# A change to a kernel

A Trainium2 kernel in raw Bass. Each change is traced through the code before it is run; then its result is given, and at the end why.

## The inputs

From the reference program:

~~~python
kernel_name = 'mk_conv_seq_d2_conv_nchw256_8c8d96'
~~~

The reference program's inputs, by name, type and shape:

~~~text
x: float32 [4, 256, 64, 64]
L0_conv_w1: float32 [128, 256, 7, 7]
L0_conv_b1: float32 [128]
L0_conv_w2: float32 [49, 128, 1, 1]
L0_conv_b2: float32 [49]
L1_conv_w1: float32 [64, 256, 1, 1]
L1_conv_g1: float32 [64]
L1_conv_b1: float32 [64]
L1_conv_w2: float32 [64, 64, 3, 3]
L1_conv_g2: float32 [64]
L1_conv_b2: float32 [64]
L1_conv_w3: float32 [256, 64, 1, 1]
L1_conv_g3: float32 [256]
L1_conv_b3: float32 [256]
~~~

## The kernel

This version passes the check below. Parts that the changes do not touch are left out, as marked.

~~~python
from contextlib import ExitStack
import numpy as np
import concourse.bass as bass
from concourse import mybir
F32 = mybir.dt.float32
F32R = mybir.dt.float32r
ALU = mybir.AluOpType
ACT = mybir.ActivationFunctionType
AX_X = mybir.AxisListType.X
P = 128
B, C, H, W = 4, 256, 64, 64
CB = C // P
# ... lines 13 to 16 left out
SH, SW = H // 2, W // 2
SPX = SH * SW
HALF = SPX // 2
HR = SH // 2
PAD = K // 2
NT = SH // 4
MID1 = 64
STEPS = 4 * B
# ... lines 25 to 27 left out
PAIRS = 2 * B
XC = W + 2 * PAD + 2
XLEN = SH * XC + 6
# ... lines 31 to 47 left out
WHOLE_AT = [n + 1 for n, t in enumerate(SUMS[3] + SUMS[6]) if t[0] == WHOLE]
# ... lines 49 to 51 left out
CHUNKS = len(ORDER)
NCHUNK = PAIRS * CHUNKS
# ... lines 54 to 59 left out
DRAIN = STEPS - LAG
PXB = 12 * SW
TSTRIDE = PXB + 4
PXSTRIDE = 2 * NT * TSTRIDE - 4
# ... lines 64 to 67 left out
TILES = [[t for t in range(NT) if window(h, t)[0] < window(h, t)[1]] for h in range(2)]
# ... lines 69 to 79 left out
def build(nc, x, w1, b1, w2, b2, v1, g1, c1, v2, g2, c2, v3, g3, c3, out):
    bands = nc.dram_tensor("bands", (BANDS,), F32, kind="Internal").ap()
    x1_dram = nc.dram_tensor("x1_dram", (STEPS, CB, P, SPX), F32, kind="Internal").ap()
    y1_dram = nc.dram_tensor("y1_dram", (STEPS, MID1, SPX), F32, kind="Internal").ap()
    top = ExitStack()
    with top:
        def sem(name):
            return top.enter_context(nc.semaphore(name))
        def sb(stack, name, shape, dt=F32):
            return stack.enter_context(nc.sbuf_tensor(name, shape, dt))
        ps = top.enter_context(nc.psum_tensor("ps", [P, 8, 512], F32))
        psR = [ps[:, 0, :], ps[:, 1, :]]
        psXT, psB, psU = ps[:, 5, :], ps[:, 6, :], ps[:, 7, :]
        psW = [ps[:, 3, :], ps[:, 4, :], ps[:, 7, :], ps[:, 6, :]]
        ident = sb(top, "ident", [P, P])
        gavg = sb(top, "gavg", [P, P])
        stats1 = sb(top, "stats1", [MID1, 2 * STEPS, 6])
        bn = sb(top, "bn", [P, 8])
        l0 = ExitStack()
        w_hi = sb(l0, "w_hi", [P, CB, NW, NF], F32R)
# ... lines 100 to 105 stand in the diff
        v1pack = sb(l0r, "v1pack", [P, CB, P], F32R)
        bias = sb(l0r, "bias", [P, BANK])
        wide = sb(l0r, "wide", [P, 4, 4, K * SW])
        up = sb(l0r, "up", [P, 4, 3 * KP])
        dn = sb(l0r, "dn", [P, 4, 3 * KP])
        edge = sb(l0r, "edge", [P, 8])
        inside = sb(l0r, "inside", [P, 4, K])
        smx = sb(l0r, "smx", [P, 3, 16])
        w2T = sb(l0r, "w2T", [P, KP])
        l0a = ExitStack()
        w1raw = sb(l0a, "w1raw", [P, CB, P, KK])
        wf = sb(l0a, "wf", [P, K, NF])
        wpart = sb(l0a, "wpart", [P, 2, NF])
        wsum = sb(l0a, "wsum", [P, 3, NF])
        w2raw = sb(l0a, "w2raw", [KK, P])
        v1raw = sb(l0a, "v1raw", [MID1, C])
# ... lines 122 to 126 left out
        l0a.close()
        l0b = ExitStack()
# ... lines 129 to 141 left out
        raw = sb(l0b, "raw", [P, NT, PXB])
        l0b.close()
        l0r.close()
        l0.close()
        l1 = ExitStack()
# ... lines 147 to 157 left out
        l0d = ExitStack()
        xq2 = sb(l0d, "xq2", [P, 4, CB, 8, W])
        xT2_hi = sb(l0d, "xT2_hi", [P, NT, C], F32R)
        xT2_lo = sb(l0d, "xT2_lo", [P, NT, C], F32R)
        band2_hi = sb(l0d, "band2_hi", [P, NT, WIN, SW], F32R)
        band2_lo = sb(l0d, "band2_lo", [P, NT, WIN, SW], F32R)
# ... lines 164 to 167 left out
        l0d.close()
        h2s = ExitStack()
# ... lines 170 to 172 left out
        h2s.close()
        h1_hi = sb(l1, "h1_hi", [P, B, 2, SH + 1, SW + 2], F32R)
        h1_lo = sb(l1, "h1_lo", [P, B, 2, SH + 1, SW + 2], F32R)
        x1in = sb(l1, "x1in", [P, X1_SLOTS, 4, SPX])
        l1.close()
        outs = [y[:, 4 * k:4 * k + 4, :].rearrange("p i e -> p (i e)").rearrange("p (r c) -> p r c", c=W) for k in range(2)]
        zeroed, consts, masked = sem("zeroed"), sem("consts"), sem("masked")
        small_loaded, bn_loaded, w1_loaded = sem("small_loaded"), sem("bn_loaded"), [sem("w1_loaded0"), sem("w1_loaded1")]
        bands_zero, edge_done = sem("bands_zero"), sem("edge_done")
        prep_pe, prep_dve = sem("prep_pe"), sem("prep_dve")
        weff_done, whi_done, wf_done, wlo_done = sem("weff_done"), sem("whi_done"), sem("wf_done"), sem("wlo_done")
        v1_hi_done, v1_lo_done = sem("v1_hi_done"), sem("v1_lo_done")
        wmade, wsum_hi_done, wsum_lo_done = sem("wmade"), sem("wsum_hi_done"), sem("wsum_lo_done")
        x_loaded = [sem(f"x_loaded{i}") for i in range(XBUFS)]
        pads_done, a_done, b_done, c_done = sem("pads_done"), sem("a_done"), sem("b_done"), sem("c_done")
        sig_dve, sig_pool, sig_step = sem("sig_dve"), sem("sig_pool"), sem("sig_step")
        sig_hi_done, sig_lo_done, chunk_done = sem("sig_hi_done"), sem("sig_lo_done"), sem("chunk_done")
        comb_done, spilled, add_done = sem("comb_done"), sem("spilled"), sem("add_done")
        max_done, sub_done, exp_done = sem("max_done"), sem("sub_done"), sem("exp_done")
        norm_done, probs_done = sem("norm_done"), sem("probs_done")
        scattered, raw_loaded = sem("scattered"), [sem("raw_loaded0"), sem("raw_loaded1")]
        bt_done, band_hi_done, band_lo_done = sem("bt_done"), sem("band_hi_done"), sem("band_lo_done")
        xq_loaded = [sem("xq_loaded0"), sem("xq_loaded1")]
        xq2_loaded = [sem(f"xq2_loaded{i}") for i in range(4)]
        xt_done, xT_hi_done, xT_lo_done = sem("xt_done"), sem("xT_hi_done"), sem("xT_lo_done")
        unit_done, x1_hi_done, x1_done, x1_lo_done = sem("unit_done"), sem("x1_hi_done"), sem("x1_done"), sem("x1_lo_done")
        y_done, yhalf_done, y1_done = sem("y_done"), sem("yhalf_done"), sem("y1_done")
        y1_stat = sem("y1_stat")
        x1_stored, y1_stored = [sem("x1_stored0"), sem("x1_stored1")], [sem("y1_stored0"), sem("y1_stored1")]
        v_loaded = sem("v_loaded")
        y_loaded, borders, corners, vt_done, v_hi_done, v_lo_done = sem("y_loaded"), sem("borders"), sem("corners"), sem("vt_done"), sem("v_hi_done"), sem("v_lo_done")
        bn_dve, bn_pe, bn_act = sem("bn_dve"), sem("bn_pe"), sem("bn_act")
        relu1, h1_hi_done, h1_lo_done = sem("relu1"), sem("h1_hi_done"), sem("h1_lo_done")
        relu2, h2_hi_done, h2_lo_done, h2_lo_pool = sem("relu2"), sem("h2_hi_done"), sem("h2_lo_done"), sem("h2_lo_pool")
        c2_done, c2_copied, c2_stat = sem("c2_done"), sem("c2_copied"), sem("c2_stat")
        c3_done, c3_stat = sem("c3_done"), sem("c3_stat")
        f_done, f_added, f_out = sem("f_done"), sem("f_added"), sem("f_out")
        x1_back = [sem(f"x1_back{k}") for k in range(X1_SLOTS)]
        out_stored = [sem("out_stored0"), sem("out_stored1")]
        block = top.enter_context(nc.Block())
        def schedule(q):
            conv = q // 2 if q < 2 * PAIRS else None
            first = SLOTS * q
            image = q - LAG if 0 <= q - LAG < STEPS else None
            tail = q - LAG - 1 if 0 <= q - LAG - 1 < STEPS else None
            coming = q - LAG + 1 if 0 <= q - LAG + 1 < STEPS else None
            soft = q // 2 - 1 if q % 2 == 0 and 0 <= q // 2 - 1 < PAIRS else None
# ... lines 220 to 225 left out
        def every_fourth(flat, t):
            return flat[:, 2 * t:2 * t + 8 * SH * JN - 6].rearrange("p (m b) -> p m b", b=2)[:, ::4, :]
# ... lines 228 to 235 left out
        def last_unit(t):
            return max(i for i, (h, tt) in enumerate(UNITS) if tt == t)
        def band_cols(t):
            return (P if t == 0 else SW), (2 * P if t == NT - 1 else 3 * P - SW)
# ... lines 240 to 246 left out
        def wait_slot(eng, g, t):
            if g >= DRAIN:
                if g > DRAIN:
                    eng.wait_ge(unit_done, len(UNITS) * (g - 1) + last_unit(t) + 1)
                else:
                    eng.wait_ge(chunk_done, NCHUNK)
            elif t >= 4:
                eng.wait_ge(unit_done, len(UNITS) * g + last_unit(t - 4) + 1)
            elif g:
# ... lines 256 to 258 left out
                return band2_hi[:, t, :, :], band2_lo[:, t, :, :]
            return band_hi[:, t % 4, :, :], band_lo[:, t % 4, :, :]
        def xT_pair(g, pt):
            if g >= DRAIN:
                return xT2_hi[:, 2 * pt:2 * pt + 2, :], xT2_lo[:, 2 * pt:2 * pt + 2, :]
            at = (NT * g + 2 * pt) % XT_SLOTS
            return xT_hi[:, at:at + 2, :], xT_lo[:, at:at + 2, :]
        def wait_xT(eng, g, pt):
            if g >= DRAIN:
                if g > DRAIN:
                    eng.wait_ge(unit_done, len(UNITS) * (g - 1) + last_unit(2 * pt + 1) + 1)
                else:
                    eng.wait_ge(chunk_done, NCHUNK)
                return
            before = NT * g + 2 * pt + 1 - XT_SLOTS
            if before >= 0:
# ... lines 275 to 280 stand in the diff
            return [ps[:, 0, :], ps[:, 1, :]] if second(g, h) else [ps[:, 3, :], ps[:, 4, :]]
        def x1_of(g, h):
            return (x1_2, x1_2_hi, x1_2_lo) if second(g, h) else (x1, x1_hi, x1_lo)
        def y1_of(g):
            return y1_2 if g >= DRAIN and g % 2 else y1
        def before_half(g, h):
            if g > DRAIN:
                return 2 * g + h - 1
            return None if second(g, h) else 2 * g + h
        turns = []
        def take(kind, g, i):
            late = [t for t in turns if t[4]]
            now = (kind, g, i) == ("proj", DRAIN - 1, 1) or g >= DRAIN
            turns.append((kind, g, i, (2, 5, 6, 7)[len(late) % 4] if now else 5 + len(turns) % 3, now))
        for q in range(2 * PAIRS):
            conv, first, image, tail, coming, soft = schedule(q)
            for kind, of, i in (("band", image, 0), ("x", image, 0), ("band", image, 1), ("band", image, 2),
# ... lines 298 to 300 left out
                if of is not None:
                    take(kind, of, i)
        for g in range(DRAIN, STEPS):
            if g == DRAIN + 1:
                take("proj", g - 1, 1)
            for t in range(NT):
# ... lines 307 to 312 left out
        take("proj", STEPS - 1, 1)
        turn_of = {t[0:3]: n for n, t in enumerate(turns)}
        def turn_bank(kind, g, i):
            return ps[:, turns[turn_of[kind, g, i]][3], :]
        def take_bank(eng, kind, g, i):
            n = turn_of[kind, g, i]
            held = [t for t in turns[0:n] if t[3] == turns[n][3]]
            if held:
                before, gb, ib = held[-1][0:3]
                if before == "band":
                    eng.wait_ge(band_lo_done, NT * gb + ib + 1)
                elif before == "x":
# ... lines 325 to 327 left out
            else:
                if g >= DRAIN - 1:
                    eng.wait_ge(comb_done, COMBOS * PAIRS)
            return turn_bank(kind, g, i)
        def h1_part(h1, i, a):
            return h1[64 * a:64 * a + 64, i // 2, i % 2, a:a + SH, 1:SW + 1]
# ... lines 334 to 349 left out
        def _(sp):
            def load_x(i):
                if i >= 2 * PAIRS:
# ... lines 353 to 357 left out
                src = x[n, cb * P:(cb + 1) * P].rearrange("p (r a) w -> p r a w", a=2)[:, :, a, :]
                sp.dma_start(xflat(i)[:, 0:SH * XC].rearrange("p (r c) -> p r c", c=XC)[:, :, 2 * PAD:2 * PAD + W], src
# ... lines 360 to 369 left out
                    for i in range(CB):
                        load_x(i)
            load_x(2)
            sp.wait_ge(zeroed, 1)
            total = BANDS
            zeros = wide.rearrange("p w r e -> p (w r e)")
            cut = P * 16 * K * SW
            sp.dma_start(bands[0:cut].rearrange("(p e) -> p e", p=P), zeros).then_inc(bands_zero, 16)
            sp.dma_start(bands[cut:total].rearrange("(p e) -> p e", p=P), zeros[:, 0:(total - cut) // P]).then_inc(bands_zero, 16)
            for g in range(2):
                for i, t in enumerate((g1, c1, g2, c2)):
                    sp.dma_start(bn[64 * g:64 * g + 64, i:i + 1], t.rearrange("(p a) -> p a", a=1)).then_inc(bn_loaded, 16)
            for i, t in enumerate((g3, c3)):
                for cb in range(CB):
                    sp.dma_start(bn[:, 4 + 2 * i + cb:5 + 2 * i + cb],
# ... lines 385 to 394 stand in the diff
                    sp.wait_ge(xt_done, 4 * (g - 1) + pt + 3)
                else:
                    sp.wait_ge(chunk_done, 1)
                n, a = g // 4, (g // 2) % 2
                for cb in range(CB):
                    src = x[n, cb * P:(cb + 1) * P].rearrange("p (r a) w -> p r a w", a=2)[:, 8 * pt:8 * pt + 8, a, :]
                    if g > DRAIN:
                        sp.dma_start(xq2[:, pt, cb, :, :], src).then_inc(xq2_loaded[pt], 16)
                    else:
                        sp.dma_start(xq[:, pt % 2, cb, :, :], src).then_inc(xq_loaded[pt % 2], 16)
            def spill(s, first):
                sp.wait_ge(comb_done, comb(s, C_ZERO - 1 if first == 1 else C_INF))
                if s:
                    sp.wait_ge(add_done, 2 * s)
                cols = slice(1, 3) if first == 1 else slice(0, 4, 3)
                sp.dma_start(up[0:P - 2, cols, :], logit[2:P, cols, 0:3 * KP]).then_inc(spilled, 16)
                sp.dma_start(dn[2:P, cols, :], logit[0:P - 2, cols, BANK - 3 * KP:BANK]).then_inc(spilled, 16)
            def scatter(s):
                sp.wait_ge(probs_done, s + 1)
                for h in range(2):
                    if s:
                        sp.wait_ge(raw_loaded[h], 16 * 2 * s)
                n = (K - 1) * SW + K
                for row in range(4):
                    dst = bass.AP(tensor=bands.tensor, offset=32 * row * PXSTRIDE + (row + 1) * SW - PAD,
                                  ap=[[TSTRIDE, P], [8 * PXSTRIDE + 1, 4], [1, n]])
# ... lines 421 to 433 stand in the diff
                if g >= STEPS - LAG:
                    sp.dma_start(y[64 * a:64 * a + 64, 2 * n + b, :], y1_of(g)[:, :, :].rearrange("m h e -> m (h e)")).then_inc(y1_stored[g % 2], 16)
                else:
                    sp.dma_start(y1_dram[g], y1[:, :, :].rearrange("m h e -> m (h e)")).then_inc(y1_stored[g % 2], 16)
            def load_y(i):
                n, a, b = i // 4, (i // 2) % 2, i % 2
                sp.wait_ge(y1_stored[i % 2], 16 * (i // 2 + 1))
                sp.dma_start(y[64 * a:64 * a + 64, 2 * n + b, :], y1_dram[i]).then_inc(y_loaded, 16)
            def half(q):
                conv, first, image, tail, coming, soft = schedule(q)
                if soft is not None:
                    spill(soft, 0)
                if image is not None:
                    load_xq(image, 2)
                if q % 2 == 1 and conv is not None:
                    load_x(2 * conv + XBUFS)
                if tail is not None:
                    store_y(tail)
                if image is not None:
                    load_xq(image, 3)
                if soft is not None:
                    scatter(soft)
                if q % 2 == 1 and conv is not None:
                    load_x(2 * conv + 1 + XBUFS)
                    spill(conv, 1)
                if coming is not None:
                    load_xq(coming, 0)
                    load_raw(coming, 0)
                if coming is not None:
                    load_xq(coming, 1)
                    load_raw(coming, 1)
            def load_v():
                sp.wait_ge(chunk_done, NCHUNK)
                sp.wait_ge(comb_done, COMBOS * PAIRS)
                for g in range(2):
                    sp.dma_start(v3raw[:, :, g, :], v3.rearrange("(b p) m x y -> p b (m x y)", p=P)).then_inc(v_loaded, 16)
                    sp.dma_start(v2raw[:, g, :], v2.rearrange("o i y x -> o (i y x)")).then_inc(v_loaded, 16)
# ... lines 471 to 490 stand in the diff
            for i in range(4, STEPS - LAG):
                load_y(i)
            store_y(DRAIN + 2)
            for h in range(2):
                sp.wait_ge(x1_stored[h], 16 * STEPS)
            def load_x1(u):
                n, cb = u // 2, u % 2
                sp.dma_start(x1in[:, u % X1_SLOTS, :, :], x1_dram[4 * n:4 * n + 4, cb].rearrange("s p e -> p s e")
                             ).then_inc(x1_back[u % X1_SLOTS], 16)
            sp.wait_ge(y1_stat, 2 * STEPS)
            for h in range(2):
                sp.wait_ge(y1_stored[h], 16 * STEPS // 2)
            for u in range(X1_SLOTS):
                load_x1(u)
            for u in range(8):
# ... lines 506 to 511 left out
        def _(pool):
# ... lines 513 to 517 left out
            for c0, c1 in ((0, 2 * PAD), (2 * PAD + W, XC)):
                pool.memset(xbuf[:, :, 0:SH * XC].rearrange("p i (r c) -> p i r c", c=XC)[:, :, :, c0:c1], 0.0).then_inc(consts, 1)
            pool.memset(xbuf[:, :, SH * XC:XLEN], 0.0).then_inc(consts, 1)
            pool.wait_ge(consts, 11)
            puts = [(ident[:, :], 1.0, 0), (gavg[:, :], 0.5, 0), (gavg[:, :], 0.5, 64), (gavg[:, :], 0.5, -64)]
            for i, (t, value, off) in enumerate(puts):
# ... lines 524 to 543 left out
            def c_of(i):
                pool.wait_ge(b_done, i + 1)
                n = SH * XC // 2
# ... lines 547 to 551 left out
            def pads(i):
                s, cb = divmod(i, 2)
                if i + XBUFS >= 2 * PAIRS:
# ... lines 555 to 557 left out
                pool.memset(xflat(i)[:, XC - 2:XC - 2 + (SH - 1) * XC].rearrange("p (r c) -> p r c", c=XC)[:, :, 0:8], 0.0).then_inc(pads_done, 1)
                pool.memset(xflat(i)[:, SH * XC - 2:XLEN], 0.0).then_inc(pads_done, 1)
# ... lines 560 to 565 left out
            def slot(k):
                if 0 < k < NCHUNK - RING + 2:
                    sig_lo(k + RING - 2)
                if 0 < k < NCHUNK - RING + 1:
                    signal(k + RING - 1)
                for i in range(2 * PAIRS):
# ... lines 572 to 577 left out
            signal(2)
            sig_lo(1)
            sig_lo(2)
            for i in range(5):
                filter_lo(i)
            c_of(0)
            for i in range(5, CB * len(WHOLES)):
                if i == 15:
                    sig_lo(3)
                    signal(4)
                filter_lo(i)
            for k in range(NCHUNK):
                slot(k)
            pool.wait_ge(chunk_done, NCHUNK)
            pool.wait_ge(sig_lo_done, NCHUNK)
            for t in (v2_hi, v2_lo, v3_hi, v3_lo):
# ... lines 594 to 611 stand in the diff
                                   ).then_inc(h2_lo_pool, 1)
        @block.scalar
        def _(act):
            def copy(dst, src):
                return act.activation(dst, src, ACT.Copy)
            act.wait_ge(prep_pe, 3)
            for kb in range(CB):
                copy(v1pack[:, kb, 0:MID1], psXT[:, kb * MID1:(kb + 1) * MID1]).then_inc(v1_hi_done, 1)
            act.wait_ge(consts, 11)
            def sig_hi(k):
                made(act, k)
                if k >= RING:
                    act.wait_ge(chunk_done, k - RING + 1)
                copy(split(k, 0), positions(whole[:, k % TBUFS, :], 0, 2)).then_inc(sig_hi_done, 1)
            def whole_hi(i):
                cb, j = divmod(i, len(WHOLES))
# ... lines 628 to 655 left out
            def x_out(g, h):
                if g > DRAIN:
                    act.wait_ge(x1_stored[h], 16 * g)
                elif h == 1 and g < DRAIN:
                    act.wait_ge(x1_stored[0], 16 * (g + 1))
                elif h == 0 and g:
                    act.wait_ge(x1_stored[1], 16 * g)
# ... lines 663 to 667 left out
                act.dma_start(x1_dram[g][:, :, h * HALF:(h + 1) * HALF].rearrange("b p e -> p b e"),
                              x1_of(g, h)[0][:, :, :]).then_inc(x1_stored[h], 16)
            def xT(g, pt):
                act.wait_ge(xt_done, 4 * g + pt + 1)
                wait_xT(act, g, pt)
                copy(xT_pair(g, pt)[0], turn_bank("x", g, pt).rearrange("p (t c) -> p t c", c=C)).then_inc(xT_hi_done, 1)
            def bandhi(g, t):
                act.wait_ge(bt_done, NT * g + t + 1)
# ... lines 676 to 678 left out
            def yhalf(g, h):
                act.wait_ge(y_done, 2 * g + h + 1)
                if g > DRAIN:
                    act.wait_ge(y1_stored[g % 2], 16 * (g // 2))
                elif 0 < g < DRAIN:
                    act.wait_ge(y1_stored[(g - 1) % 2], 16 * ((g + 1) // 2))
                copy(y1_of(g)[:, h, :], turn_bank("proj", g, h)[MID1:P, :]).then_inc(yhalf_done, 1)
            def exponentials(s):
                act.wait_ge(sub_done, s + 1)
                act.activation(probs[:, :, :, 0], smx[:, 1, :].rearrange("p (w r) -> p w r", r=4), ACT.Exp, scale=-1.0).then_inc(exp_done, 1)
                act.activation(probs[:, :, :, 1:KK], probs[:, :, :, 1:KK], ACT.Exp).then_inc(exp_done, 1)
            def half(q):
                conv, first, image, tail, coming, soft = schedule(q)
                for part in range(2 * SLOTS):
                    if part == 0 and tail is not None:
                        x_hi(tail, 1)
                        x_out(tail, 1)
                    if image is not None:
# ... lines 697 to 710 left out
                            x_out(image, 0)
                    if part == 6 and tail is not None:
                        yhalf(tail, 1)
                    if part == 6 and soft is not None:
                        exponentials(soft)
                    if part == 12 and image is not None:
                        xT(image, 3)
                    if part % 2 and conv is not None and 0 < first + part // 2 < NCHUNK - RING + 2:
                        sig_hi(first + part // 2 + RING - 2)
                if image is not None:
                    bandhi(image, 7)
                    yhalf(image, 0)
            def drain(g):
                x_hi(g - 1, 1)
                if g == DRAIN + 1:
                    yhalf(g - 1, 1)
# ... lines 727 to 740 stand in the diff
                x_out(g, 0)
                yhalf(g, 0)
            def prepare():
                act.wait_ge(corners, 4)
                act.wait_ge(vt_done, 2)
                for a in range(2):
                    rows = slice(64 * a, 64 * a + 64)
                    for dst, ty in v2_blocks(v2_hi)[3 * a:3 * a + 3]:
                        copy(dst, v2_of(rows, ty)).then_inc(v_hi_done, 1)
                    copy(v3_hi[rows, a, :], psR[1][rows, C:2 * C]).then_inc(v_hi_done, 1)
            for q in range(2 * PAIRS):
                half(q)
            for g in range(DRAIN, STEPS):
                drain(g)
            x_hi(STEPS - 1, 1)
            yhalf(STEPS - 1, 1)
            x_out(STEPS - 1, 1)
            def root(i, k):
                act.wait_ge(bn_dve, k)
                act.activation(mv[:, 8:10], mv[:, 6:8], ACT.Sqrt).then_inc(bn_act, 1)
            root(1, BN1_ROOT)
# ... lines 762 to 768 stand in the diff
                        act.wait_ge(y1_stored[h], 16 * STEPS // 2)
                act.activation(y[:, i, :], y[:, i, :], ACT.Relu, bias=shift[:, 0:1], scale=scale[:, 0:1]).then_inc(relu1, 1)
                act.wait_ge(relu1, i + 1)
                for a in range(2):
                    copy(h1_part(h1_hi, i, a), y_part(i, a)).then_inc(h1_hi_done, 1)
            act.wait_ge(h1_lo_done, 16)
            for k in range(16):
                act.wait_ge(c2_done, k + 1)
                copy(y[:, k // 2, (k % 2) * HALF:(k % 2 + 1) * HALF], ps[:, k % 8, :]).then_inc(c2_copied, 1)
            root(2, BN2_ROOT)
            act.wait_ge(bn_dve, BN2_END)
            for i in range(8):
                if i == 0:
                    act.wait_ge(c2_copied, 16)
                act.activation(y[:, i, :], y[:, i, :], ACT.Relu, bias=shift[:, 1:2], scale=scale[:, 1:2]).then_inc(relu2, 1)
                act.wait_ge(relu2, i + 1)
# ... lines 785 to 798 left out
        def _(pe):
# ... lines 800 to 826 left out
            def conv_part(k, part):
# ... lines 828 to 834 left out
                    pe.wait_ge(sig_lo_done, k + 1)
                    if cb == 0:
                        if point in (TWO, ONE, MINUS):
                            if s:
                                pe.wait_ge(comb_done, comb(s - 1, {TWO: C_ZERO, ONE: C_INF, MINUS: C_ZERO - 1}[point]))
                        else:
                            pe.wait_ge(comb_done, comb(s, {HALF1: C_ONE, MHALF: C_DIFF, ZERO: C_HALF - 1, INF: C_MHALF - 1}[point]))
                todo = [(q, rho) for q in range(len(taps)) for rho in range(4)]
                cut = len(todo) // 2
                for q, rho in todo[:cut] if part == 0 else todo[cut:]:
                    at = 16 * (JN * rho + q)
                    hi, lo = (ring[:, k % RING, i, at:at + P] for i in range(2))
                    w = taps[q]
                    mm = mm3(ps[:, BANKS[point], KP * rho:KP * rho + NF], hi, lo, w_hi[:, cb, w, :], w_lo[:, cb, w, :],
                             (cb, q, rho) == (0, 0, 0), (cb, q, rho) == (CB - 1, len(taps) - 1, 3), skip_group_check=True)
                if part == 1:
                    mm.then_inc(chunk_done, 1)
            def band_T(g, t):
                pe.wait_ge(raw_loaded[0], 16 * (g + 1))
                if t >= 3:
                    pe.wait_ge(raw_loaded[1], 16 * (g + 1))
                bank = take_bank(pe, "band", g, t)
# ... lines 857 to 868 stand in the diff
                bank = take_bank(pe, "x", g, pt)
                for t in range(2):
                    for kb in range(CB):
                        mm = pe.transpose(bank[:, t * C + kb * P:t * C + (kb + 1) * P],
                                          src[:, kb, 4 * t:4 * t + 4, g % 2::2], ident[:, :])
                mm.then_inc(xt_done, 1)
            def unit(g, i):
                h, t = UNITS[i]
                first = t == TILES[h][0]
                if first and before_half(g, h):
                    pe.wait_ge(x1_lo_done, 2 * before_half(g, h))
                    pe.wait_ge(x1_done, 2 * before_half(g, h))
                elif first and g:
                    pe.wait_ge(comb_done, COMBOS * PAIRS)
                if first and (g, h) == (DRAIN + 1, 1):
                    pe.wait_ge(v_lo_done, 8)
                pe.wait_ge(band_lo_done, NT * g + t + 1)
# ... lines 886 to 895 left out
            def proj(g, h):
                bank = take_bank(pe, "proj", g, h)
                for cb in range(CB):
                    pe.wait_ge(x1_hi_done, 4 * g + 2 * h + cb + 1)
                    pe.wait_ge(x1_lo_done, 4 * g + 2 * h + cb + 1)
                    for j, r in enumerate(x1_of(g, h)[1:3]):
# ... lines 902 to 904 left out
            def half(q):
                conv, first, image, tail, coming, soft = schedule(q)
                for part in range(2 * SLOTS + 1):
                    if image is not None:
# ... lines 909 to 912 left out
                    if part == 5 and tail is not None:
                        proj(tail, 1)
                    if image is not None:
# ... lines 916 to 942 left out
                    if conv is not None and part < 2 * SLOTS:
                        conv_part(first + part // 2, part % 2)
            def drain(g):
# ... lines 946 to 948 left out
                for t in range(NT):
# ... lines 950 to 972 left out
            for q in range(2 * PAIRS):
                half(q)
            for g in range(DRAIN, STEPS):
                drain(g)
            proj(STEPS - 1, 1)
# ... lines 978 to 984 left out
            pe.wait_ge(borders, 8)
            for k in range(16):
# ... lines 987 to 990 left out
                for i, t in enumerate(taps):
# ... lines 992 to 995 left out
                    src = n1, xb % 2, slice(r0, r0 + HR), slice(c0, c0 + SW)
                    mm = mm3(ps[:, k % 8, :], v2_hi[:, t, :], v2_lo[:, t, :],
                             h1_hi[:, src[0], src[1], src[2], src[3]], h1_lo[:, src[0], src[1], src[2], src[3]],
# ... lines 999 to 1005 left out
            for k in range(64):
# ... lines 1007 to 1009 left out
                elif k % 8 == 0:
# ... lines 1011 to 1023 left out
        def _(dve):
# ... lines 1025 to 1028 left out
            for i, cols in enumerate((ident[:, 14::16], ident[:, 0::16], ident[:, 0:16], ident[:, P - 16:P],
# ... lines 1030 to 1062 left out
            def filters(cb, v):
                dve.wait_ge(wf_done, K * cb + v + 1)
                for kind, to, factor, a, b in SUMS[v]:
# ... lines 1066 to 1071 left out
                    filter_op(wsum[:, i % 3, :], factor, wf[:, 5, :] if a is None else wpart[:, a, :], wpart[:, b, :])
            def signal(k):
# ... lines 1074 to 1081 left out
                def make(factor, a, b, done):
                    dve.scalar_tensor_tensor(out=dst, in0=a, scalar=factor, in1=b, op0=ALU.mult, op1=ALU.add).then_inc(done, 1)
# ... lines 1084 to 1094 left out
            def a_of(i):
                s, cb = divmod(i, 2)
                dve.wait_ge(sig_dve, signals(chunk_at(s, TWO, cb)))
                n = 2 * (SH * XC // 2 + 2)
# ... lines 1099 to 1101 left out
            def b_of(i):
# ... lines 1103 to 1105 left out
                a, b = (xflat(i)[:, o:o + SH * XC].rearrange("p (m c) -> p m c", c=8)[:, :, 0:4] for o in (2, 6))
                dve.scalar_tensor_tensor(out=pairs2.rearrange("p (m c) -> p m c", c=4), in0=a, scalar=-0.25, in1=b,
                                         op0=ALU.mult, op1=ALU.add).then_inc(b_done, 1)
            def signal_slot(k):
                if k + RING - 1 < NCHUNK:
# ... lines 1111 to 1130 left out
            def combine(s, i):
                point = (ONE, MINUS, MINUS, TWO, TWO, TWO, TWO, HALF1, HALF1, HALF1, HALF1, MHALF, MHALF, MHALF, MHALF, ZERO, INF)[i]
                dve.wait_ge(chunk_done, chunk_at(s, point, CB - 1) + 1)
# ... lines 1134 to 1140 left out
                if i < C_TWO:
                    dst, src, factor = {C_ONE: (me[:, :], bias[:, :], -2 / 3), C_SUM: (mo[:, :], me[:, :], -2 / 9),
                                        C_DIFF: (me[:, :], me[:, :], 2 / 9)}[i]
                elif i < C_HALF:
                    y = i - C_TWO
                    dst, src, factor = logit[:, y, :], (me if y % 2 else mo)[:, :], 2 / 45 * 2 ** y
                else:
# ... lines 1148 to 1150 left out
                    dst = src = logit[:, y, :]
                dve.scalar_tensor_tensor(out=dst, in0=m, scalar=factor, in1=src, op0=ALU.mult, op1=ALU.add).then_inc(comb_done, 1)
            def softmax_top(s):
                dve.wait_ge(spilled, 64 * (s + 1))
                dve.wait_ge(comb_done, COMBOS * (s + 1))
                for i, (t, r0) in enumerate(((up, 4), (dn, 3))):
# ... lines 1157 to 1170 left out
            def softmax_end(s):
                dve.wait_ge(exp_done, 2 * s + 2)
                m = smx[:, 0:2, :].rearrange("p i (w r) -> p i w r", r=4)
                dve.tensor_reduce(m[:, 0], probs[:, :, :, :], AX_X, ALU.add).then_inc(norm_done, 1)
                dve.wait_ge(norm_done, 3 * s + 1)
                dve.reciprocal(smx[:, 1, :], smx[:, 0, :]).then_inc(norm_done, 1)
                dve.wait_ge(norm_done, 3 * s + 2)
                part = me[:, 0:16 * K].rearrange("p (w r v) -> p w r v", r=4, v=K)
                dve.tensor_tensor(part, m[:, 1].unsqueeze(3).to_broadcast([P, 4, 4, K]),
                                  inside[:, :, :].unsqueeze(2).to_broadcast([P, 4, 4, K]), ALU.mult).then_inc(norm_done, 1)
                dve.wait_ge(norm_done, 3 * s + 3)
                if s:
                    dve.wait_ge(scattered, 64 * s)
                dve.tensor_tensor(wide.rearrange("p w r (u c) -> p (w r) u c", c=SW)[:, :, :, 0:K],
                                  probs.rearrange("p w r (u v) -> p (w r) u v", v=K),
                                  me[:, 0:16 * K].rearrange("p (m v) -> p m v", v=K).unsqueeze(2).to_broadcast([P, 16, K, K]),
                                  ALU.mult).then_inc(probs_done, 1)
# ... lines 1188 to 1193 left out
            def xT(g, pt):
                dve.wait_ge(xT_hi_done, 4 * g + pt + 1)
                wait_xT(dve, g, pt)
                hi, lo = xT_pair(g, pt)
                minus(lo, turn_bank("x", g, pt).rearrange("p (t c) -> p t c", c=C), hi.bitcast(F32)).then_inc(xT_lo_done, 1)
            def bandlo(g, t):
                dve.wait_ge(band_hi_done, NT * g + t + 1)
# ... lines 1201 to 1205 left out
            def y_out(g, h):
# ... lines 1207 to 1209 left out
                dve.bn_stats(stats1[:, 2 * g + h, :], y1_of(g)[:, h, :]).then_inc(y1_stat, 1)
            def half(q):
# ... lines 1212 to 1215 left out
                for part in range(2 * SLOTS):
                    if part == 0 and soft is not None:
                        combine(soft, C_INF)
                    if part in (0, 7) and tail is not None:
                        y_out(tail, part // 7)
                    if image is not None:
# ... lines 1222 to 1229 left out
                    if part == 2 and tail is not None:
                        x_lo(tail, 1)
                    if part == 12 and image is not None:
                        x_lo(image, 0)
                        xT(image, 3)
                    if conv is not None:
                        for i in combos.get(part, ()):
                            combine(conv, i)
                    if part == 4 and soft is not None:
                        softmax_top(soft)
                    if part == 7 and soft is not None:
                        softmax_end(soft)
                    if conv is not None:
                        if part % 2:
                            signal_slot(first + part // 2)
                        if q % 2 == 1 and conv + 1 < PAIRS and part in (7, 9):
                            (a_of if part == 7 else b_of)(2 * conv + 2)
                        if q % 2 == 1 and conv + 1 < PAIRS and part == 13:
                            a_of(2 * conv + 3)
                        if q % 2 == 0 and conv and part == 1:
                            b_of(2 * conv + 1)
                if image is not None:
                    bandlo(image, 7)
            def drain(g):
                if g == DRAIN:
                    combine(PAIRS - 1, C_INF)
                y_out(g - 1, 0)
                x_lo(g - 1, 1)
                if g == DRAIN + 1:
# ... lines 1259 to 1264 stand in the diff
                        if g == DRAIN:
# ... lines 1266 to 1273 stand in the diff
            def prepare():
                dve.wait_ge(v_hi_done, 8)
                for a in range(2):
                    rows = slice(64 * a, 64 * a + 64)
                    for k in range(3 * a, 3 * a + 3):
                        (lo, ty), (hi, _) = v2_blocks(v2_lo)[k], v2_blocks(v2_hi)[k]
                        minus(lo, v2_of(rows, ty), hi.bitcast(F32)).then_inc(v_lo_done, 1)
                    minus(v3_lo[rows, a, :], psR[1][rows, C:2 * C], v3_hi[rows, a, :].bitcast(F32)).then_inc(v_lo_done, 1)
            for q in range(2 * PAIRS):
                half(q)
            for g in range(DRAIN, STEPS):
                drain(g)
            y_out(STEPS - 1, 0)
            x_lo(STEPS - 1, 1)
            y_out(STEPS - 1, 1)
            done = [0]
            def link(op):
                done[0] += 1
                op.then_inc(bn_dve, 1)
                dve.wait_ge(bn_dve, done[0])
            def affine(i, width, var, mean, gamma, beta, roots):
                link(dve.tensor_scalar(mv[:, 6:8], var, EPS, None, ALU.add))
                dve.wait_ge(bn_act, roots)
                sc, sh = scale[:, i:i + width], shift[:, i:i + width]
                link(dve.reciprocal(mv[:, 10:12], mv[:, 8:10]))
                link(dve.tensor_tensor(sc, mv[:, 10:10 + width], gamma, ALU.mult))
                link(dve.tensor_tensor(mv[:, 12:12 + width], mean, sc, ALU.mult))
                link(dve.tensor_tensor(sh, beta, mv[:, 12:12 + width], ALU.subtract))
            def norm(i, pes):
                link(dve.bn_aggr(mv[:, 0:2], stats[:, :, :].rearrange("p k e -> p (k e)")))
                dve.wait_ge(bn_pe, pes)
                link(dve.tensor_copy(mv[:, 2:3], ps[:, 7, 0:1]))
                link(dve.tensor_tensor(mv[:, 3:4], mv[:, 0:1], mv[:, 2:3], ALU.subtract))
                link(dve.scalar_tensor_tensor(out=mv[:, 4:5], in0=mv[:, 3:4], scalar=mv[:, 3:4], in1=mv[:, 1:2],
                                              op0=ALU.mult, op1=ALU.add))
                dve.wait_ge(bn_pe, pes + 1)
                link(dve.tensor_copy(mv[:, 5:6], ps[:, 7, 0:1]))
                affine(i, 1, mv[:, 5:6].to_broadcast([P, 2]), mv[:, 2:3], bn[:, 2 * i:2 * i + 1],
# ... lines 1312 to 1323 stand in the diff
                    dve.wait_ge(h1_hi_done, 2 * i + a + 1)
                    minus(h1_part(h1_lo, i, a), y_part(i, a), h1_part(h1_hi, i, a).bitcast(F32)).then_inc(h1_lo_done, 1)
            for k in range(16):
                dve.wait_ge(c2_copied, k + 1)
                dve.bn_stats(stats[:, k, :], y[:, k // 2, (k % 2) * HALF:(k % 2 + 1) * HALF]).then_inc(c2_stat, 1)
            dve.wait_ge(c2_stat, 16)
            norm(1, 2)
            for i in range(H2_DVE):
                dve.wait_ge(h2_hi_done, i + 1)
                minus(h2_lo[:, i, :], y[:, i, :], h2_hi[:, i, :].bitcast(F32)).then_inc(h2_lo_done, 1)
            for k in range(64):
                dve.wait_ge(c3_done, k + 1)
                dve.bn_stats(stats3[:, k % 2, k // 2, :], ps[:, k % 8, :]).then_inc(c3_stat, 1)
            dve.wait_ge(c3_stat, 64)
            for cb in range(CB):
                link(dve.bn_aggr(mv[:, 2 * cb:2 * cb + 2], stats3[:, cb, :, :].rearrange("p k e -> p (k e)")))
# ... lines 1340 to 1367 left out
~~~

## The check

Each version is built for the chip and then run in the instruction-level simulator with its race detector on. The run must end, and the outputs must be finite and agree with the reference within bounds. A version can fail by a data race, a semaphore race, a deadlock, NaN or inf, wrong values, a read of memory that it has not written, or a refusal by the build. The simulator fills memory that was never written with NaN and refuses most reads of bytes that still belong to an earlier tile.

## Change 1, to the kernel above

~~~diff
--- before.py
+++ after.py
@@ -100,6 +100,9 @@
         w_lo = sb(l0, "w_lo", [P, CB, NW, NF], F32R)
         ring = sb(l0, "ring", [P, RING, 2, SIG], F32R)
         xbuf = sb(l0, "xbuf", [P, XBUFS, XLEN])
+        l0e = ExitStack()
+        raw2 = sb(l0e, "raw2", [P, 4, PXB])
+        l0e.close()
         pairs2 = sb(l0, "pairs2", [P, 4 * 8 * JN * 4])
         whole = sb(l0, "whole", [P, TBUFS, SIG])
         l0r = ExitStack()
@@ -275,6 +278,10 @@
                 eng.wait_ge(unit_done, len(UNITS) * (before // NT) + last_unit(before % NT) + 1)
         def late(g, h):
             return 2 * g + h >= 2 * DRAIN - 1
+        def raw_of(g, t):
+            if g == STEPS - 1:
+                return raw2[:, t, :] if t < 4 else raw[:, t - 4, :]
+            return raw[:, t, :]
         def second(g, h):
             return g >= DRAIN and h == 1
         def psX(g, h):
@@ -385,10 +392,8 @@
                                  t[cb * P:(cb + 1) * P].rearrange("(p a) -> p a", a=1)).then_inc(bn_loaded, 16)
             sp.wait_ge(bands_zero, 32)
             def load_xq(g, pt):
-                if g == DRAIN + 1:
+                if g > DRAIN:
                     sp.wait_ge(chunk_done, NCHUNK)
-                elif g > DRAIN + 1:
-                    sp.wait_ge(xt_done, 4 * (g - 1) + pt + 1)
                 elif pt >= 2:
                     sp.wait_ge(xt_done, 4 * g + pt - 1)
                 elif g:
@@ -421,13 +426,20 @@
                     sp.dma_start(dst, wide[:, :, row, 0:n]).then_inc(scattered, 16)
             def load_raw(g, h):
                 sp.wait_ge(scattered, 64 * (g // 2 + 1))
-                if g:
-                    sp.wait_ge(bt_done, NT * (g - 1) + (5 if h == 0 else NT))
+                if g == STEPS - 1:
+                    sp.wait_ge(chunk_done, NCHUNK)
+                    if h == 1:
+                        sp.wait_ge(bt_done, NT * (g - 1) + 5)
+                    place = raw2[:, :, :] if h == 0 else raw[:, 0:4, :]
                 else:
-                    sp.wait_ge(chunk_done, 1)
+                    if g:
+                        sp.wait_ge(bt_done, NT * (g - 1) + (5 if h == 0 else NT))
+                    else:
+                        sp.wait_ge(chunk_done, 1)
+                    place = raw[:, 4 * h:4 * h + 4, :]
                 src = bass.AP(tensor=bands.tensor, offset=(8 * h + g % 2) * TSTRIDE,
                               ap=[[PXSTRIDE, P], [2 * TSTRIDE, 4], [1, PXB]])
-                sp.dma_start(raw[:, 4 * h:4 * h + 4, :], src).then_inc(raw_loaded[h], 16)
+                sp.dma_start(place, src).then_inc(raw_loaded[h], 16)
             def store_y(g):
                 sp.wait_ge(y1_done, 2 * g + 2)
                 n, a, b = g // 4, (g // 2) % 2, g % 2
@@ -471,20 +483,20 @@
             for q in range(2 * PAIRS):
                 half(q)
             spill(PAIRS - 1, 0)
-            load_v()
             for pt in (2, 3):
                 load_xq(DRAIN, pt)
-            for pt in range(4):
+            for pt in range(2):
                 load_xq(DRAIN + 1, pt)
             store_y(DRAIN - 1)
             scatter(PAIRS - 1)
+            for pt in range(2, 4):
+                load_xq(DRAIN + 1, pt)
+            load_v()
             for h in range(2):
                 load_raw(DRAIN + 1, h)
+            for h in range(2):
+                load_raw(DRAIN + 2, h)
             store_y(DRAIN)
-            for h in range(2):
-                for pt in (2 * h, 2 * h + 1):
-                    load_xq(DRAIN + 2, pt)
-                load_raw(DRAIN + 2, h)
             for i in range(4):
                 load_y(i)
             store_y(DRAIN + 1)
@@ -594,18 +606,21 @@
                 pool.memset(t[:, :, :].bitcast(F32), 0.0).then_inc(corners, 1)
             pool.wait_ge(unit_done, len(UNITS) * STEPS)
             pool.wait_ge(y_done, 2 * STEPS)
-            pool.wait_ge(x1_stored[1], 16 * STEPS)
-            pool.wait_ge(y1_stored[1], 16 * STEPS // 2)
-            pool.wait_ge(y1_stat, 2 * STEPS)
-            for i, (a, e) in enumerate(((1, 0), (0, SH))):
-                if i:
-                    pool.wait_ge(borders, 2)
-                for t in (h1_hi, h1_lo):
+            done = 0
+            for t in (h1_hi, h1_lo):
+                if t is h1_lo:
+                    pool.wait_ge(x1_stored[1], 16 * STEPS)
+                    pool.wait_ge(y1_stored[1], 16 * STEPS // 2)
+                    pool.wait_ge(y1_stat, 2 * STEPS)
+                for a, e in ((1, 0), (0, SH)):
+                    if done:
+                        pool.wait_ge(borders, done)
                     pool.memset(t[64 * a:64 * a + 64, :, :, e, 1:SW + 1].bitcast(F32), 0.0).then_inc(borders, 1)
-            pool.wait_ge(borders, 4)
-            for t in (h1_hi, h1_lo):
+                    done += 1
+                pool.wait_ge(borders, done)
                 for e in (0, SW + 1):
                     pool.memset(t[:, :, :, :, e:e + 1].bitcast(F32), 0.0).then_inc(borders, 1)
+                done += 2
             for i in range(H2_DVE, 8):
                 pool.wait_ge(h2_hi_done, i + 1)
                 pool.tensor_tensor(h2_lo[:, i, :], y[:, i, :], h2_hi[:, i, :].bitcast(F32), ALU.subtract
@@ -727,14 +742,14 @@
                     x_out(g - 1, 1)
                     prepare()
                 for t in range(NT):
+                    if t == 4 and g == DRAIN:
+                        exponentials(PAIRS - 1)
                     if t % 2 == 0:
                         xT(g, t // 2)
                     if t == 2 and g != DRAIN + 1:
                         x_out(g - 1, 1)
                     if t == 3 and g != DRAIN + 1:
                         yhalf(g - 1, 1)
-                    if t == 5 and g == DRAIN:
-                        exponentials(PAIRS - 1)
                     if t == 7:
                         x_hi(g, 0)
                     bandhi(g, t)
@@ -762,7 +777,6 @@
             act.wait_ge(bn_dve, BN1_END)
             act.wait_ge(y_loaded, 16 * (STEPS - LAG))
             act.wait_ge(unit_done, len(UNITS) * STEPS)
-            act.wait_ge(x1_stored[1], 16 * STEPS)
             for i in range(8):
                 if i == 6:
                     for h in range(2):
@@ -857,12 +871,12 @@
                 for i in range(3):
                     tile = t - 1 + i
                     if 0 <= tile < NT:
-                        src = raw[:, tile, (2 - i) * P:(3 - i) * P]
+                        src = raw_of(g, tile)[:, (2 - i) * P:(3 - i) * P]
                         mm = pe.transpose(bank[:, i * P:(i + 1) * P], src, ident[:, :])
                 mm.then_inc(bt_done, 1)
             def x_T(g, pt):
                 if g > DRAIN:
-                    pe.wait_ge(xq2_loaded[pt], 32 * (g - DRAIN))
+                    pe.wait_ge(xq2_loaded[pt], 32)
                 else:
                     pe.wait_ge(xq_loaded[pt % 2], 64 * g + 32 * (pt // 2 + 1))
                 src = xq2[:, pt, :, :, :] if g > DRAIN else xq[:, pt % 2, :, :, :]
@@ -1259,6 +1273,8 @@
                     y_out(g - 1, 1)
                     prepare()
                 for t in range(NT):
+                    if t == 4 and g == DRAIN:
+                        softmax_end(PAIRS - 1)
                     if t % 2 == 0:
                         xT(g, t // 2)
                     if t == 3:
@@ -1266,8 +1282,6 @@
                             softmax_top(PAIRS - 1)
                         if g != DRAIN + 1:
                             y_out(g - 1, 1)
-                    if t == 5 and g == DRAIN:
-                        softmax_end(PAIRS - 1)
                     if t == 7:
                         x_lo(g, 0)
                     bandlo(g, t)
@@ -1312,12 +1326,12 @@
                        bn[:, 2 * i + 1:2 * i + 2], i + 1)
             dve.wait_ge(bn_loaded, 16 * 12)
             dve.wait_ge(y1_stat, 2 * STEPS)
-            dve.wait_ge(x1_stored[0], 16 * STEPS)
-            dve.wait_ge(x1_stored[1], 16 * STEPS)
             link(dve.bn_aggr(mv[0:MID1, 0:2], stats1[:, :, :].rearrange("p k e -> p (k e)")))
             dve.wait_ge(bn_pe, 1)
             link(dve.tensor_scalar(mv[:, 2:4], ps[:, 7, 0:2], 2.0, None, ALU.mult))
             affine(0, 1, mv[:, 3:4].to_broadcast([P, 2]), mv[:, 2:3], bn[:, 0:1], bn[:, 1:2], 1)
+            dve.wait_ge(x1_stored[0], 16 * STEPS)
+            dve.wait_ge(x1_stored[1], 16 * STEPS)
             dve.wait_ge(y1_stored[1], 16 * STEPS // 2)
             for i in range(8):
                 for a in range(2):
~~~

### Trace

1. The hunks in order.
 - `raw2` [P, 4, PXB] is opened and closed after `xbuf`, so `pairs2` and `whole` reuse its bytes.
 - `raw_of` picks `raw2` for tiles 0-3 and `raw[:, t - 4]` for tiles 4-7 at g = STEPS - 1.
 - `load_xq` waits only on `chunk_done` for g > DRAIN.
 - `load_raw` gets a branch for g = STEPS - 1 with new waits and destinations.
 - The SP tail moves `load_v`, drops `load_xq(DRAIN + 2)`, and issues both loads of DRAIN + 2 before `store_y(DRAIN)`.
 - The Pool border memsets run `h1_hi` first, with the store waits moved before `h1_lo`.
 - ACT's `exponentials` and DVE's `softmax_end` move from t == 5 to t == 4.
 - ACT loses its `x1_stored[1]` wait before relu 1.
 - `band_T` reads through `raw_of`; `x_T` waits `xq2_loaded[pt]` for 32.
 - DVE's `x1_stored` waits move behind the first `affine`.

2. Constants. STEPS = 4 * 4 = 16, PAIRS = 8, NT = 8, PXB = 384. The tail stores DRAIN, DRAIN+1 and DRAIN+2, and the removed code loaded up to DRAIN + 2, so LAG = 3, DRAIN = 13 and STEPS - 1 = 15. `raw2` takes 4 * 384 * 4 = 6144 bytes per partition.

3. Does dropping the xq2 reload leave stale input for g = 15? The source is `x[n, ...]` with `n, a = g // 4, (g // 2) % 2`. For g = 14 this is (3, 1) and for g = 15 also (3, 1). The column parity is taken later by `g % 2::2` in `x_T`. The same bytes serve both. Two DMAs of 16 per pt give 32, matching `pe.wait_ge(xq2_loaded[pt], 32)`, and no later increment exists. This closes.

4. Are the bytes of `raw2` free when `load_raw(15, 0)` writes them? The branch waits `chunk_done` at NCHUNK. PE waits `sig_lo_done` k + 1 before a chunk, so the sig_lo work reading `whole`, and the signals behind it, are over. Where `l0d` ends relative to `xbuf` depends on lines left out, so an overlap there cannot be summed. Nothing printed shows one.

5. Is `raw[:, 0:4]` free for `load_raw(15, 1)`? It waits `bt_done` at 8 * 14 + 5 = 117, which is band_T(14, 4) done. Band t reads tiles t-1..t+1, so bands 5-7 read tiles 4-7 only. Tiles 0-3 are finished. At g = 15, t = 0 reads raw2 tiles 0 and 1, t = 3 reads raw2 tiles 2 and 3 and raw[0], with `raw_loaded[1]` waited from t = 3. t = 7 reads raw[2] and raw[3]. The indices are right.

6. Do the counts of `raw_loaded` remain unambiguous? Each load increments `raw_loaded[h]` by 16, so after g = 13 it stands at 14 * 16 = 224. `load_raw(14, 0)` takes it to 240, and `load_raw(15, 0)` to 256. PE waits `pe.wait_ge(raw_loaded[0], 16 * (g + 1))`, which is 240 for g = 14.

 In the old code `load_raw(15, 0)` waited `bt_done` at 8 * 14 + 5 = 117. PE could only reach that count after passing its 240 wait, so the two increments were separated.

 In the new code the SP order is load_raw(14, 0), load_raw(14, 1), load_raw(15, 0). Could some wait between the first and third imply the first has landed? load_raw(14, 1) waits `scattered` 512 and `bt_done` 8 * 13 + 8 = 112, which is band 7 of g = 13. load_raw(15, 0) waits `scattered` 512 and `chunk_done` NCHUNK. All of these are met without load_raw(14, 0) finishing.

 Two DMAs on one semaphore are therefore in flight together, with PE waiting for the intermediate value 240. The Trainium skill's DMA page states that each participating engine posts its own increment, that completion is not FIFO per issuing engine, and that two in-flight DMAs sharing a semaphore let a wait pass before the first has fully landed. Engine increments of load 15 can fill the 240, and band_T(14, 0) can then read `raw[:, 0:2]` partly unwritten by load 14. Nothing closes this.

7. Does `raw_loaded[1]` suffer likewise? load_raw(15, 1) waits `bt_done` 117. Band (14, 3) has then passed its `raw_loaded[1]` wait at 240. This half is ordered.

8. Can the new SP order deadlock? `scatter(7)` waits `probs_done` 8, from `softmax_end(7)` at t = 4 of DVE drain(13). That waits `exp_done` 16 from ACT at its own t = 4, which needs `sub_done` from softmax_top at t = 3. `spill(7, 0)` precedes these on SP. `load_v` precedes `load_raw(14)`, so `prepare` in drain(14) can be fed. `store_y(13)` now follows a wait on bt_done 117, and its dependent is `yhalf(15, ...)`, which waits `y1_stored[1]` 112, later than band (14, 4). PE lines 950-972 are left out. No cycle is visible.

9. Border counts: `h1_hi` rows raise `borders` to 1 and 2 with a wait at 1, then a wait at 2, and columns to 4. `h1_lo` waits 4, raises to 5, waits 5, raises to 6, waits 6, and ends at 8, which matches PE's `wait_ge(borders, 8)`.

10. Does early `h1_hi` touch live data? It starts where `xq2` starts and spans 4 * 2 * 33 * 34 * 4 = 35904 bytes. xq2 takes 16384 and the two xT2 tensors 8192 each, so it ends 3136 bytes into `band2_hi`, provided that tensor is at least that long. The readers of these are PE transposes and units, covered by `unit_done` 8-tile totals at STEPS. The x1_2 stores and y1 buffers lie further on; DVE keeps its `x1_stored` and `y1_stored` waits before `h1_lo`. ACT's dropped wait looks sound. The DVE links before the moved waits write `mv`, `scale` and `shift`, whose placement is left out.

11. Weighing. The deciding fault is step 6: `raw_loaded[0]` at 240 can be met by increments of load 14 or load 15, since no wait separates them. This holds as an ordering gap on every schedule, independent of timing, and a detector of semaphore races meets it at band_T(14, 0). The data consequence, a stale read of `raw`, follows only from that wait. The `raw2` placement stays unsettled but shows no fault. The forecast is a semaphore race.

Verdict before the run: it fails with a semaphore race (chance of passing: 14 in 100).

### Result

The version failed with a semaphore race.

~~~text
SemaphoreRace: PE (I-7976) waits for semaphore $142 raw_loaded0 >= 240, which can be met by SP (I-517) (incremented it to 240) and also by SP (I-523) (incremented it to 256): on hardware the wait may pass after either.
~~~

## Trying a fix

Step 6 found this. PE (I-7976) is its wait in `band_T` at g = 14 for `raw_loaded0 >= 240`; SP (I-517) is `load_raw(14, 0)`, reaching 240, and SP (I-523) is `load_raw(15, 0)`, reaching 256. A separate semaphore for `raw2` keeps the early load and removes the ambiguity.

~~~diff
--- before.py
+++ after.py
@@ -195,4 +195,5 @@
         norm_done, probs_done = sem("norm_done"), sem("probs_done")
         scattered, raw_loaded = sem("scattered"), [sem("raw_loaded0"), sem("raw_loaded1")]
+        raw2_loaded = sem("raw2_loaded")
         bt_done, band_hi_done, band_lo_done = sem("bt_done"), sem("band_hi_done"), sem("band_lo_done")
         xq_loaded = [sem("xq_loaded0"), sem("xq_loaded1")]
@@ -440,5 +441,6 @@
                 src = bass.AP(tensor=bands.tensor, offset=(8 * h + g % 2) * TSTRIDE,
                               ap=[[PXSTRIDE, P], [2 * TSTRIDE, 4], [1, PXB]])
-                sp.dma_start(place, src).then_inc(raw_loaded[h], 16)
+                loaded = raw2_loaded if (g, h) == (STEPS - 1, 0) else raw_loaded[h]
+                sp.dma_start(place, src).then_inc(loaded, 16)
             def store_y(g):
                 sp.wait_ge(y1_done, 2 * g + 2)
@@ -865,5 +867,8 @@
                     mm.then_inc(chunk_done, 1)
             def band_T(g, t):
-                pe.wait_ge(raw_loaded[0], 16 * (g + 1))
+                if g == STEPS - 1:
+                    pe.wait_ge(raw2_loaded, 16)
+                else:
+                    pe.wait_ge(raw_loaded[0], 16 * (g + 1))
                 if t >= 3:
                     pe.wait_ge(raw_loaded[1], 16 * (g + 1))
~~~

`raw_loaded[0]` now ends at 240, and `raw2_loaded` has one increment, to 16, which PE awaits at g = 15. `load_raw(15, 1)` still waits `bt_done` 117, so `raw_loaded[1]` stays ordered. The new risks are one more semaphore and a left-out wait that might count 256. The larger doubt is a hidden overlap of `raw2` or a moved load with bytes still in use; nothing printed shows one. Chance of passing: 80 in 100.

The patched version passed the check.

The run confirms that, with `raw2_loaded` counting the load into `raw2`, neither the race nor a second fault shows in the simulator; the patched version was not run on a chip. The patch cures the fault and gives up nothing of the change, at the price of one more semaphore. The feared left-out wait for 256 and overlap of `raw2` did not show. No other printed place needs the same mending.

## Why change 1 failed

The message reports a wait that either of two increments can meet. An increment that the wait does not count is safe when it is ordered after the wait, or after the increments that the wait counts; the one from `load_raw(15, 0)` is ordered after neither. In the kernel before the change, `sp.wait_ge(bt_done, NT * (g - 1) + (5 if h == 0 else NT))` protected these lines: PE reaches that count only after its own wait on the earlier load.

A chip could be harmed: the Trainium skill's DMA page says engines post their increments separately and two in-flight DMAs on one semaphore can fill a wait early, so `raw` could be transposed while partly stale (not run).

The trace in hindsight. Step 6 decided it, by showing that no SP wait between the two loads implies the first has landed. Step 10 is inexact in one sentence: it names only PE as reader of those tensors, while DVE's `xT` also reads `xT2_hi` through `hi.bitcast(F32)`, and the wait it cites counts `len(UNITS) * STEPS` units, not 8 tiles a step.

Step 4 rests on left-out lines for where `l0d` and `whole` lie. Step 8 leaves PE's drain lines unseen. Step 10 places the x1 and y1 buffers "further on", a guess from lines not printed. The patched version keeps these placements, orders and border counts, so in the simulator they raise no fault. The layout question for a chip is untouched by that. Step 7's ordered `raw_loaded[1]` also stands unchanged in the patched version. The trace named no second fault, and the run showed none.

To carry over. When a change drops a wait that held back a DMA load, for instance because the load gets its own buffer, check whether that wait also ordered its increment behind a consumer's wait for a lower count of the same semaphore, or behind the increments which that wait counts. If neither order is left, restore one or give the load its own semaphore.
